# A change to a kernel

A Trainium2 kernel in raw Bass for eight cores. Each change is traced through the code before it is run; then its result is given, and at the end why.

## The inputs

From the reference program:

~~~python
kernel_name = 'mk_prb_d2_jaxref_r8_24f289'
~~~

The reference program's inputs, by name, type and shape, before any split over the cores:

~~~text
L0_attn_x: float32 [16, 512, 128]
L0_attn_Q: float32 [64, 128, 16]
L0_attn_K: float32 [64, 128, 16]
L0_attn_V: float32 [64, 128, 16]
L0_attn_W: float32 [128, 64, 16]
L0_ffn_w_gate: int32 [384, 128]
L0_ffn_w_up: int32 [384, 128]
L0_ffn_w_down: int32 [128, 384]
L1_attn_Wq: float32 [128, 128]
L1_attn_Wv: float32 [128, 128]
L1_attn_Wo: float32 [128, 128]
L1_attn_bo: float32 [128]
L1_ffn_router_w: float32 [8, 128]
L1_ffn_w_gate: float32 [8, 256, 128]
L1_ffn_w_up: float32 [8, 256, 128]
L1_ffn_w_down: float32 [8, 128, 256]
~~~

## The kernel

This version passes the check below. Parts that the changes do not touch are left out, as marked.

~~~python
from contextlib import ExitStack
import numpy as np
import concourse.bass as bass
from concourse import mybir
F32 = mybir.dt.float32
F16 = mybir.dt.float16
BF16 = mybir.dt.bfloat16
I32 = mybir.dt.int32
ALU = mybir.AluOpType
ACT = mybir.ActivationFunctionType
AX_X = mybir.AxisListType.X
P = 128
CORES = 8
ALL_BATCH, SEQ, D = 16, 512, 128
BATCH = ALL_BATCH // CORES
NB = SEQ // P
NT = BATCH * NB
H = 16
DQ = 64
NPAIR = H // 2
UNITS = BATCH * NPAIR
# ... lines 22 to 25 left out
DH = D // H
STRIP = 32
NG = H * STRIP // P
GH = P // STRIP
MAXIMA = NB * GH
GROUPS = BATCH * NG
ROT_BASE = 10000.0
EPS = 1e-5
ROOT_BITS = 0x5F3759DF
INT_SCALE = float(np.float32(1.0 / 127.0))
QK_SCALE = float(np.float32((DQ / D) ** 0.5 / DQ ** 0.5))
OUT_SCALE = 1.0 / H
ROT_SCALE = float(np.float32(DH ** -0.5))
# ... lines 39 to 45 stand in the diff
    emb = np.concatenate([freqs, freqs], axis=-1)
    cos, sin = np.cos(emb), np.sin(emb)
    sign = np.where(np.arange(DH) < DH // 2, -1.0, 1.0).astype(np.float32)
    sin_signed = sin * sign
    k = cos + sin_signed
    k_hi = k.astype(np.float16)
    k_lo = (k - k_hi.astype(np.float32)).astype(np.float16)
    keys = np.zeros((P, GH, 2, SEQ), np.float16)
# ... lines 54 to 62 left out
def wait(eng, sem, value):
    if value > 0:
        eng.wait_ge(sem, value)
class Core:
    pass
def build(nc, dram, out):
    c = Core()
    c.dram, c.out = dram, out
    with ExitStack() as ctx:
# ... lines 72 to 74 left out
        c.xT = [sb("xT_hi", [P, BATCH * SEQ], F16), sb("xT_lo", [P, BATCH * SEQ], F16)]
        c.ident = sb("ident", [P, P])
# ... lines 77 to 95 left out
        psum = ctx.enter_context(nc.psum_tensor("psum", [P, 8 * 512], F32))
        c.banks = lambda first, n=1: psum[:, first * 512:(first + n) * 512]
# ... lines 98 to 104 left out
        c.norm0 = Norm(nc, c, ctx, "norm0", (5, 7))
        c.norm1 = Norm(nc, c, ctx, "norm1", (7, 0), newton=4)
        c.ffn0 = Gated(nc, c, ctx, "ffn0", 1, c.ffn, c.ffn_down, NHID, gate=(2, 3, 5), up=(0, 4, 2), out=(1,),
                       first_batch=1)
        c.experts = Gated(nc, c, ctx, "moe", E, c.moe, c.moe_down, NFH, gate=(6, 2), up=(7, 3), out=(4, 5),
                          last_out=(0, 1, 5, 6))
        with ExitStack() as layer0:
# ... lines 112 to 116 left out
            c.weights = Weights(nc, c, ctx, layer0)
# ... lines 118 to 121 left out
def warm_up(nc, c, pe, count):
    for _ in range(count):
        pe.matmul(c.banks(2)[:, 0:P], c.identb[:, :], c.identb[:, :], start=True, stop=True)
def program(nc, c):
    w, norm0, at0, ffn, at1, experts, beside = (
        c.weights, c.norm0, c.attention0, c.ffn0, c.attention1, c.experts, c.beside)
    expert_units = range(BATCH * E)
    x_added = at1.nth("after", "out")
    with nc.Block() as block:
        @block.sync
        def _(sp):
            w.load_first(sp)
            for u in range(UNITS):
                at0.move(sp, u)
                w.load_later(sp, u)
            experts.store(sp)
        @block.tensor
# ... lines 139 to 145 stand in the diff
            at0.tensor_turn_last(pe)
            at0.project_out(pe, at0.last - 1)
            pe.wait_ge(at0.exp_done, 3 * 2 * UNITS)
            ffn.tensor_gate_up(pe, 0, 0)
            w.wait_constants(pe)
# ... lines 151 to 171 left out
                    if u == 1:
                        at1.project_out(pe, "after")
                    experts.tensor_down(pe, u - 1)
            experts.tensor_down_last(pe, expert_units[-1])
        @block.scalar
# ... lines 177 to 183 stand in the diff
            beside.scalar(act, UNITS - 1, 1)
            at0.scalar_turn_last(act)
            ffn.scalar_tanh(act, 0, 0)
            ffn.scalar_tanh(act, 0, 1)
            ffn.scalar_tanh(act, 0, 2)
# ... lines 189 to 194 left out
            for u in expert_units:
                if u > 0:
                    for k in range(NFH):
                        experts.scalar_silu(act, u, k)
                        if u == 1 and k == 0:
                            at1.scalar_last_out(act)
                for k in range(NFH):
# ... lines 202 to 211 stand in the diff
            at1.vector_maxima(dve, range(0, 4))
            ffn.vector_multiply(dve, 0, 0)
            at1.vector_maxima(dve, range(4, 6))
            ffn.vector_multiply(dve, 0, 1)
            at1.vector_maxima(dve, range(6, at1.AHEAD))
# ... lines 217 to 223 left out
            for u in expert_units:
                if u > 0:
# ... lines 226 to 230 left out
                    if u == 1:
                        at1.add(dve, "after", BATCH - 1)
                    experts.vector_mix(dve, u - 1, at1.spare_emptied, x_added)
            experts.vector_mix(dve, BATCH * E - 1, at1.spare_emptied, x_added)
        @block.gpsimd
        def _(pool):
            w.constants(pool)
            pool.wait_ge(norm0.lo_done, 1)
# ... lines 239 to 244 left out
            c.norm1.newton(pool, 0)
            c.norm1.normalise(pool, 0)
# ... lines 247 to 259 left out
class Weights:
    QUARTER = H // 4 * 2 * DQ
    def __init__(self, nc, c, ctx, layer0):
        def sb(name, shape, dt=F32):
            return layer0.enter_context(nc.sbuf_tensor(f"loaded_{name}", shape, dt))
        def sem(name):
            return ctx.enter_context(nc.semaphore(f"w_{name}"))
        self.c = c
        self.qk, self.v, self.w = sb("qk", [P, H * 2 * DQ]), sb("v", [P, H * DQ]), sb("w", [P, NPAIR * D])
        self.ffn_int, self.ffn = sb("ffn_int", [P, 2 * HID], I32), sb("ffn", [P, 2 * HID])
# ... lines 270 to 276 stand in the diff
        self.hi_done, self.first_split = sem("hi_done"), sem("first_split")
        self.pool_hi, self.pool_scaled, self.split_done = sem("pool_hi"), sem("pool_scaled"), sem("split_done")
        self.piece_hi, self.piece_split = sem("piece_hi"), sem("piece_split")
        self.ident_ready = sem("ident_ready")
        qk = [a[:, :, :].rearrange("p h d -> p (h d)") for a in c.QK]
        self.first = self.qk[:, 0:self.QUARTER], [a[:, 0:self.QUARTER] for a in qk]
        quarters = [slice(n * self.QUARTER, (n + 1) * self.QUARTER) for n in range(4)]
        w = [a[:, :, :].rearrange("p h d -> p (h d)") for a in c.W]
        halves = [slice(n * NPAIR * D // 2, (n + 1) * NPAIR * D // 2) for n in range(2)]
        self.rest = [
            ("v", "v", 16, self.v[:, :], [a[:, :] for a in c.VT]),
            ("qk1", "qk1", 16, self.qk[:, quarters[1]], [a[:, quarters[1]] for a in qk]),
            ("w0", "w", 16, self.w[:, halves[0]], [a[:, halves[0]] for a in w]),
            ("w", "w", 16, self.w[:, halves[1]], [a[:, halves[1]] for a in w]),
# ... lines 291 to 297 left out
        pairs = [slice(e, e + 2) for e in range(0, E, 2)]
# ... lines 299 to 305 left out
    def wait_pieces(self, eng):
        eng.wait_ge(self.piece_split, len(self.pieces))
    def split_pieces(self, pool, first, end):
        for n in range(first, end):
# ... lines 310 to 312 left out
            pool.tensor_scalar(hi, src, 1.0, 1.0, ALU.mult, ALU.mult).then_inc(self.piece_hi, 1)
            pool.wait_ge(self.piece_hi, n + 1)
            pool.tensor_tensor(lo, src, hi, ALU.subtract).then_inc(self.piece_split, 1)
    def wait_split(self, eng, name):
        eng.wait_ge(self.split_done, [r[0] for r in self.rest].index(name) + 1)
    def wait_constants(self, eng):
        eng.wait_ge(self.loaded["constants"], 16 * (4 + GH))
# ... lines 320 to 330 stand in the diff
    def load_later(self, sp, step):
        c, dram, loaded = self.c, self.c.dram, self.loaded
        if step == 0:
            sp.dma_start(self.ffn_int[:, :], dram["ffn"]).then_inc(loaded["ffn"], 16)
            sp.dma_start(self.down_int[:, :], dram["ffn_down"]).then_inc(loaded["ffn"], 16)
        elif step == 1:
            sp.dma_start(self.wqv[:, :, :], dram["wqv"]).then_inc(loaded["layer1"], 16)
            sp.dma_start(self.router[:, :], dram["router"]).then_inc(loaded["layer1"], 16)
            sp.dma_start(c.wo[:, :], dram["wo"]).then_inc(loaded["constants"], 16)
            sp.dma_start(c.bo[:, :], dram["L1_attn_bo"].rearrange("(a d) -> a d", a=1).broadcast_to([P, D])
                         ).then_inc(loaded["constants"], 16)
            sp.dma_start(c.rot[:, :, :, :], dram["rot"]).then_inc(loaded["constants"], 16)
            sp.dma_start(c.rank[:, :], dram["rank"]).then_inc(loaded["constants"], 16)
        elif step < 6:
            at = slice((step - 2) * E // 4, (step - 1) * E // 4)
            sp.dma_start(self.moe[:, at, :, :], dram["moe"][:, at, :, :]).then_inc(
                loaded[f"moe{step - 2}"], 16)
        elif step < 8:
            at = slice((step - 6) * E // 2, (step - 5) * E // 2)
            sp.dma_start(self.moe_down[:, at, :, :], dram["moe_down"][:, at, :, :]).then_inc(
                loaded[f"moe_down{step - 6}"], 16)
        elif step < 8 + GH:
            s = step - 8
            sp.dma_start(c.keys[:, s, :, :], dram["keys"][:, s, :, :]).then_inc(loaded["constants"], 16)
    def load_quarter(self, eng, n):
        at = slice(n * self.QUARTER, (n + 1) * self.QUARTER)
        eng.dma_start(self.qk[:, at], self.c.dram["qk"][:, at]).then_inc(self.loaded[f"qk{n}"], 16)
    def high_half(self, act):
        src, (hi, _) = self.first
        act.wait_ge(self.loaded["qk0"], 16)
        act.activation(hi, src, ACT.Copy).then_inc(self.hi_done, 1)
    def low_half(self, dve):
        src, (hi, lo) = self.first
        dve.wait_ge(self.hi_done, 1)
        dve.tensor_tensor(lo, src, hi, ALU.subtract).then_inc(self.first_split, 1)
    def constants(self, pool):
        c, ready = self.c, self.ident_ready
        pool.memset(c.ident[:, :], 0.0).then_inc(ready, 1)
        pool.memset(c.causal[:, :], 0.0).then_inc(ready, 1)
        pool.wait_ge(ready, 2)
        pool.affine_select(out=c.ident[:, :], in_=c.ident[:, :], compare_op=ALU.not_equal, fill=1.0,
# ... lines 372 to 375 left out
        pool.tensor_copy(c.identb[:, :], c.ident[:, :]).then_inc(ready, 1)
        pool.tensor_copy(c.ident16[:, :], c.ident[:, :]).then_inc(ready, 1)
    def split(self, pool, first, end):
        for n in range(first, end):
# ... lines 380 to 383 left out
            if name == "ffn":
                pool.tensor_scalar(self.ffn[:, :], self.ffn_int[:, :], INT_SCALE, 1.0, ALU.mult, ALU.mult)
                pool.tensor_scalar(self.down[:, :], self.down_int[:, :], INT_SCALE, 1.0, ALU.mult, ALU.mult
                                   ).then_inc(self.pool_scaled, 1)
                pool.wait_ge(self.pool_scaled, 1)
                pool.wait_ge(self.c.attention0.prob_ready, self.BEFORE_SPLIT[name] + 1)
            pool.tensor_scalar(hi, src, 1.0, 1.0, ALU.mult, ALU.mult).then_inc(self.pool_hi, 1)
            pool.wait_ge(self.pool_hi, n + 1)
# ... lines 392 to 398 stand in the diff
        def sem(n):
            return ctx.enter_context(nc.semaphore(f"{name}_{n}"))
        self.c, self.steps = c, self.ROOT + newton * self.NEWTON
        self.stats = sb("stats", [P, NT, 6])
        self.means, self.var, self.rstd, self.t0, self.t1 = (
# ... lines 404 to 411 stand in the diff
    def statistics(self, dve, b, x_ready, count):
        for step in range(self.steps):
            self.step(dve, b, step, x_ready, count)
    def step(self, dve, b, step, x_ready, count):
        c, chain = self.c, self.chain
        means, var, rstd, t0, t1 = self.of(b)
# ... lines 418 to 425 stand in the diff
        dve.wait_ge(chain, self.steps * b + step)
        if step == 1:
            dve.tensor_tensor(means, mean[:, :, 0], mean[:, :, 1], ALU.add)
            dve.tensor_tensor(t0, mean[:, :, 0], mean[:, :, 1], ALU.subtract)
            dve.tensor_tensor(t1, spread[:, :, 0], spread[:, :, 1], ALU.add).then_inc(chain, 1)
        elif step == 2:
            dve.tensor_scalar(means, means, 0.5, None, ALU.mult)
            dve.tensor_tensor(t0, t0, t0, ALU.mult)
            dve.tensor_scalar(t1, t1, 1.0 / D, EPS, ALU.mult, ALU.add).then_inc(chain, 1)
        elif step == 3:
# ... lines 436 to 450 stand in the diff
                                     ).then_inc(chain, 1)
    def newton(self, pool, b):
        _, var, rstd, t0, t1 = self.of(b)
        chain, done = self.chain, self.ROOT
        for _ in range(self.NEWTON):
            pool.wait_ge(chain, self.steps * b + done)
            pool.tensor_tensor(t0, rstd, rstd, ALU.mult).then_inc(chain, 1)
            pool.wait_ge(chain, self.steps * b + done + 1)
            pool.tensor_tensor(t1, t0, var, ALU.mult).then_inc(chain, 1)
            pool.wait_ge(chain, self.steps * b + done + 2)
            pool.tensor_scalar(t0, t1, -0.5, 1.5, ALU.mult, ALU.add).then_inc(chain, 1)
            pool.wait_ge(chain, self.steps * b + done + 3)
            pool.tensor_tensor(rstd, t0, rstd, ALU.mult).then_inc(chain, 1)
            done += 4
    def normalise(self, eng, b):
        c = self.c
# ... lines 467 to 477 stand in the diff
    def high_half(self, act, b, turned, count):
        act.wait_ge(turned, count)
        act.activation(self.c.xT[0][:, b * SEQ:(b + 1) * SEQ], self.bank[b], ACT.Copy).then_inc(self.hi_done, 1)
    def low_half(self, dve, b, done):
        at = slice(b * SEQ, (b + 1) * SEQ)
        dve.wait_ge(self.hi_done, b + 1)
        dve.tensor_tensor(self.c.xT[1][:, at], self.bank[b], self.c.xT[0][:, at], ALU.subtract).then_inc(done, 1)
# ... lines 485 to 493 left out
class Attention0:
    SHARE = ((3,), (2, 0), (1,))
    TURNS = (((0, 0),), ((1, 0), (3, 3 * P)), ((2, 0),))
    MOVES = 4
    def __init__(self, nc, c, ctx, memory):
        def sb(n, shape, dt=F32):
            return memory.enter_context(nc.sbuf_tensor(f"at0_{n}", shape, dt))
        def sem(n):
            return ctx.enter_context(nc.semaphore(f"at0_{n}"))
        self.c = c
        self.first, self.last = Unit(0), Unit(UNITS - 1)
        self.halves = [sb(f"halves{j}", [P, 2, SEQ], F16) for j in range(2)]
# ... lines 506 to 513 left out
        self.first_bank = [[c.banks(n)[0:DQ, :] for n in pair] for pair in ((0, 6), (7, 5))]
# ... lines 515 to 519 left out
        self.qk_ready, self.val_ready, self.s_ready, self.pT_ready, self.y_ready, self.z_ready = map(
            sem, ("qk_ready", "val_ready", "s_ready", "pT_ready", "y_ready", "z_ready"))
        self.hi_done, self.exp_done, self.pT_copied, self.val_copied, self.y_hi_done = map(
            sem, ("hi_done", "exp_done", "pT_copied", "val_copied", "y_hi_done"))
        self.max_done, self.lo_done, self.sums_inverted, self.prob_ready, self.y_lo_done, self.z_added = map(
            sem, ("max_done", "lo_done", "sums_inverted", "prob_ready", "y_lo_done", "z_added"))
        self.first_ready, self.first_hi, self.first_lo = map(sem, ("first_ready", "first_hi", "first_lo"))
        self.moved = [sem(f"moved{j}") for j in range(2)]
# ... lines 528 to 530 left out
    def xT(self, n, unit, at, size):
        first = unit.batch * SEQ + at
        return self.c.xT[n][:, first:first + size]
    def project_qk(self, pe, unit, j):
# ... lines 535 to 537 left out
        if unit.pair == 0 and j == 0:
            pe.wait_ge(c.norm0.lo_done, unit.batch + 1)
        if unit.batch == 0 and head % 4 == 0:
            if head == 0:
                pe.wait_ge(c.weights.first_split, 1)
            else:
                c.weights.wait_split(pe, f"qk{head // 4}")
# ... lines 545 to 550 left out
        if g >= 4:
            pe.wait_ge(self.lo_done, g - 2)
# ... lines 553 to 556 left out
    def project_values(self, pe, unit):
        c, u = self.c, unit.number
        if u == 0:
            c.weights.wait_split(pe, "v")
            pe.wait_ge(self.lo_done, 1)
# ... lines 562 to 567 left out
    def scores(self, pe, unit, j):
        c, u = self.c, unit.number
        g = 2 * u + j
        if g == 0:
            pe.wait_ge(c.weights.ident_ready, 5)
# ... lines 573 to 588 left out
    def turn(self, pe, unit, j, k):
        g = 2 * unit.number + j
        bank, keys = self.pT_bank[k], self.TURNS[k]
        pe.wait_ge(self.prob_ready, g + 1)
        wait(pe, self.pT_copied, 3 * (g - 1) + k + 1)
        if bank is self.pT_bank[2]:
            self.c.beside.wait_left(pe, (unit.number, j))
        for kb, at in keys:
            for i in range(kb, NB):
                mm = pe.transpose(bank[:, at + (i - kb) * P:at + (i - kb + 1) * P],
                                  self.prob[j][i][:, kb * P:(kb + 1) * P], self.c.ident[:, :])
        mm.then_inc(self.pT_ready, 1)
# ... lines 601 to 610 left out
    def project_out(self, pe, unit):
        c, u = self.c, unit.number
        if u == 0:
            c.weights.wait_split(pe, "w")
# ... lines 615 to 650 left out
    def first_halves(self, n):
        j, is_key = divmod(n, 2)
        query, key, halves = self.query[j][0:DQ, :], self.key[j][0:DQ, :, :], self.halves[j][0:DQ, :, :]
        return (key[:, 0], key[:, 1]) if is_key else (query, halves[:, 1])
    def first_high(self, act, n):
        act.wait_ge(self.first_ready, n + 1)
        act.activation(self.first_halves(n)[0], self.first_bank[n // 2][n % 2], ACT.Copy, scale=QK_SCALE
                       ).then_inc(self.first_hi, 1)
    def qk_high(self, act, unit, j):
# ... lines 660 to 662 left out
        act.activation(self.halves[j][:, 0, :], self.qk_bank(unit, j), ACT.Copy, scale=QK_SCALE
                       ).then_inc(self.hi_done, 1)
# ... lines 665 to 672 left out
    def copy_turned(self, act, unit, j, k):
        u = unit.number
        bank, keys = self.pT_bank[k], self.TURNS[k]
        wait(act, self.y_ready, u)
        act.wait_ge(self.pT_ready, 3 * (2 * u + j) + k + 1)
        for kb, at in keys:
            op = act.activation(self.probT[j][kb][:, :], bank[:, at:at + SEQ - kb * P], ACT.Copy)
        op.then_inc(self.pT_copied, 1)
    def y_high(self, act, unit):
# ... lines 682 to 684 left out
        act.activation(self.yT[0][:, :], self.mix_bank, ACT.Copy).then_inc(self.y_hi_done, 1)
# ... lines 686 to 721 left out
    def first_low(self, dve, n):
        hi, lo = self.first_halves(n)
        dve.wait_ge(self.first_hi, n + 1)
        dve.scalar_tensor_tensor(out=lo, in0=self.first_bank[n // 2][n % 2], scalar=QK_SCALE, in1=hi, op0=ALU.mult,
                                 op1=ALU.subtract).then_inc(self.first_lo, 1)
    def qk_low(self, dve, unit, j):
        dve.wait_ge(self.hi_done, 2 * unit.number + j - 1)
        dve.scalar_tensor_tensor(out=self.halves[j][:, 1, :], in0=self.qk_bank(unit, j), scalar=QK_SCALE,
                                 in1=self.halves[j][:, 0, :], op0=ALU.mult, op1=ALU.subtract
                                 ).then_inc(self.lo_done, 1)
# ... lines 732 to 747 left out
    def y_low(self, dve, unit):
        dve.wait_ge(self.y_hi_done, unit.number + 1)
        dve.tensor_tensor(self.yT[1][:, :], self.mix_bank, self.yT[0][:, :], ALU.subtract).then_inc(self.y_lo_done, 1)
    def add(self, dve, unit):
# ... lines 752 to 755 left out
        dve.scalar_tensor_tensor(out=x, in0=self.mix_bank.rearrange("p (t d) -> p t d", d=D), scalar=OUT_SCALE,
                                 in1=x, op0=ALU.mult, op1=ALU.add).then_inc(self.z_added, 1)
# ... lines 758 to 780 left out
    def move(self, sp, u):
        for j in range(2 if u else 0):
            sp.wait_ge(self.lo_done, 2 * u + j - 1)
            wait(sp, self.s_ready, 3 * (2 * u + j - 1))
            q, k = self.halves[j][0:DQ, :, :], self.halves[j][DQ:P, :, :]
            for n in range(2):
                rows = slice(n * DQ, (n + 1) * DQ)
                sp.dma_start(self.query[j][rows, :], q[:, n, :]).then_inc(self.moved[j], 16)
                sp.dma_start(self.key[j][rows, :, :], k).then_inc(self.moved[j], 16)
class Gated:
    def __init__(self, nc, c, ctx, name, n_experts, weights, down, n_hid, gate, up, out, last_out=(),
                 first_batch=0):
        def sem(n):
            return ctx.enter_context(nc.semaphore(f"{name}_{n}"))
        self.c, self.n_experts, self.weights, self.down, self.n_hid = c, n_experts, weights, down, n_hid
# ... lines 796 to 798 left out
        self.gate_ready, self.up_ready, self.gated_done, self.product_done, self.hi_done, self.lo_done = map(
            sem, ("gate_ready", "up_ready", "gated_done", "product_done", "hi_done", "lo_done"))
        self.out_ready, self.added, self.stored = map(sem, ("out_ready", "added", "stored"))
        self.gate_taken, self.curve_raised = map(sem, ("gate_taken", "curve_raised"))
# ... lines 803 to 805 left out
        for m, (bank, ready, emptied) in enumerate(((self.gate[k], self.gate_ready, self.gated_done),
                                                    (self.up[k], self.up_ready, self.product_done))):
# ... lines 808 to 811 left out
    def tensor_down(self, pe, u, tiles=range(NB)):
        e, j, out = u % self.n_experts, u % 2, self.out[u % len(self.out)]
        pe.wait_ge(self.lo_done, self.n_hid * (u + 1))
        wait(pe, self.added, u - 1)
# ... lines 816 to 823 left out
    def tensor_down_last(self, pe, u):
        e, j = u % self.n_experts, u % 2
        wait(pe, self.added, u - 1)
        for k in range(self.n_hid):
            pe.wait_ge(self.lo_done, self.n_hid * u + k + 1)
# ... lines 829 to 838 left out
    def scalar_tanh(self, act, u, k):
        act.wait_ge(self.gate_ready, self.n_hid * u + k + 1)
        act.activation(self.c.act_gate[k][:, :], self.gate[k], ACT.Tanh, scale=0.5)
        act.activation(self.c.product[k][:, :], self.gate[k], ACT.Copy, scale=0.5).then_inc(self.gate_taken, 1)
    def gpsimd_gate(self, pool, u, k):
        curve, half_gate = self.c.act_gate[k][:, :], self.c.product[k][:, :]
        pool.wait_ge(self.gate_taken, self.n_hid * u + k + 1)
        pool.tensor_scalar(curve, curve, 1.0, 1.0, ALU.add, ALU.mult).then_inc(self.curve_raised, 1)
        pool.wait_ge(self.curve_raised, self.n_hid * u + k + 1)
        pool.tensor_tensor(curve, half_gate, curve, ALU.mult).then_inc(self.gated_done, 1)
    def scalar_high(self, act, u, k):
        act.wait_ge(self.product_done, self.n_hid * u + k + 1)
        wait(act, self.out_ready, u - 1)
        act.activation(self.c.hidden[u % 2][k][0][:, :], self.c.product[k][:, :], ACT.Copy).then_inc(self.hi_done, 1)
    def gpsimd_high(self, pool, u, k):
        pool.wait_ge(self.product_done, self.n_hid * u + k + 1)
        pool.tensor_scalar(self.c.hidden[u % 2][k][0][:, :], self.c.product[k][:, :], 1.0, 1.0, ALU.mult, ALU.mult
                           ).then_inc(self.hi_done, 1)
    def low(self, eng, u, k):
        hi, lo = self.c.hidden[u % 2][k]
        eng.wait_ge(self.hi_done, self.n_hid * u + k + 1)
        eng.tensor_tensor(lo[:, :], self.c.product[k][:, :], hi[:, :], ALU.subtract).then_inc(self.lo_done, 1)
    def vector_multiply(self, dve, u, k):
        dve.wait_ge(self.gated_done, self.n_hid * u + k + 1)
        dve.wait_ge(self.up_ready, self.n_hid * u + k + 1)
        wait(dve, self.lo_done, self.n_hid * (u - 1) + k + 1)
        dve.tensor_tensor(self.c.product[k][:, :], self.c.act_gate[k][:, :], self.up[k], ALU.mult
                          ).then_inc(self.product_done, 1)
    def vector_add(self, dve, u, earlier, count):
        dve.wait_ge(self.out_ready, u + 1)
        dve.wait_ge(earlier, count)
        b = self.first_batch + u
        x = self.c.x[:, b * NB:(b + 1) * NB, :]
        dve.tensor_tensor(x, self.out[u % len(self.out)].rearrange("p (t d) -> p t d", d=D), x, ALU.add
                          ).then_inc(self.added, 1)
    def vector_mix(self, dve, u, earlier, count):
        c, b, e = self.c, self.first_batch + u // self.n_experts, u % self.n_experts
        dve.wait_ge(self.out_ready, u + 1)
        dve.wait_ge(earlier, count)
        wait(dve, self.added, u)
        for t in range(NB):
            x = c.x[:, b * NB + t, :]
            out = (self.last_out[t][:, 0:P] if u == BATCH * self.n_experts - 1 else
                   self.out[u % len(self.out)][:, t * P:(t + 1) * P])
            op = dve.scalar_tensor_tensor(out=x, in0=out, scalar=c.dense_w[:, b * NB + t, e:e + 1], in1=x,
                                          op0=ALU.mult, op1=ALU.add)
        op.then_inc(self.added, 1)
    def store(self, sp):
        out = self.c.out.rearrange("b (t p) d -> p (b t) d", p=P)
        for b in range(BATCH):
            sp.wait_ge(self.added, self.n_experts * (b + 1))
            sp.dma_start(out[:, b * NB:(b + 1) * NB, :], self.c.x[:, b * NB:(b + 1) * NB, :]).then_inc(self.stored, 16)
        sp.wait_ge(self.stored, 16 * BATCH)
class Beside:
# ... lines 893 to 900 stand in the diff
            return ctx.enter_context(nc.semaphore(f"beside_{n}"))
        self.c, self.bank = c, c.banks(7)
        self.norms = [(c.norm0, 1), (c.norm1, 0)]
        self.curve, self.half_gate, self.gated = (t[:, :] for t in c.act_gate)
        self.hidden = c.hidden[0]
        self.gate_ready, self.gate_taken, self.curve_raised, self.gated_ready = map(
            sem, ("gate_ready", "gate_taken", "curve_raised", "gated_ready"))
        self.up_ready, self.product_ready, self.hi_done, self.lo_done, self.out_ready, self.added = map(
            sem, ("up_ready", "product_ready", "hi_done", "lo_done", "out_ready", "added"))
        self.queries_ready, self.queries_taken, self.packed_turned, self.queries_turned = map(
            sem, ("queries_ready", "queries_taken", "packed_turned", "queries_turned"))
    def wait_left(self, pe, at):
        if at in self.GATE:
            pe.wait_ge(self.gate_taken, self.GATE[at] + 1)
        elif at in self.UP:
            pe.wait_ge(self.product_ready, self.UP[at] + 1)
        elif at == self.DOWN:
            pe.wait_ge(self.added, 1)
        elif at in self.TURNS:
            norm, b = self.norms[self.TURNS[at]]
            pe.wait_ge(norm.lo_done, b + 1)
        elif at == self.QUERIES:
            pe.wait_ge(self.queries_taken, 1)
        elif at in self.TURN_QUERIES:
            pe.wait_ge(self.queries_turned, self.TURN_QUERIES.index(at) + 1)
    def tensor(self, pe, u, window):
        c, at = self.c, (u, window)
        if at in (*self.GATE, *self.UP, self.DOWN, *self.TURNS, self.QUERIES, *self.TURN_QUERIES):
            pe.wait_ge(c.attention0.pT_copied, 6 * u + 3 * window)
        if at in self.GATE or at in self.UP:
            m, k, ready = (0, self.GATE[at], self.gate_ready) if at in self.GATE else (1, self.UP[at], self.up_ready)
            if at in self.GATE and k == 0:
                c.weights.wait_split(pe, "ffn_down")
# ... lines 934 to 937 left out
        elif at == self.DOWN:
            pe.wait_ge(self.lo_done, NHID)
# ... lines 940 to 946 left out
        elif at in self.TURNS:
            norm, b = self.norms[self.TURNS[at]]
            norm.turn(pe, b).then_inc(norm.turned, 1)
        elif at == self.QUERIES:
            c.weights.wait_split(pe, "wqv")
            pe.wait_ge(c.norm1.lo_done, 1)
# ... lines 953 to 957 left out
        elif at in self.TURN_QUERIES:
# ... lines 959 to 967 left out
    def scalar(self, act, u, window):
        c, at = self.c, (u, window)
        if at in self.GATE:
            act.wait_ge(self.gate_ready, self.GATE[at] + 1)
            wait(act, self.product_ready, self.GATE[at])
            act.activation(self.curve, self.bank, ACT.Tanh, scale=0.5)
            act.activation(self.half_gate, self.bank, ACT.Copy, scale=0.5).then_inc(self.gate_taken, 1)
        elif at in self.TURNS:
            norm, b = self.norms[self.TURNS[at]]
            norm.high_half(act, b, norm.turned, b + 1)
        elif at == self.QUERIES:
            act.wait_ge(self.queries_ready, 1)
            act.activation(c.q[:, :, :, :].rearrange("p t h d -> p (t h d)"), self.bank, ACT.Copy
                           ).then_inc(self.queries_taken, 1)
        elif at in self.TURN_QUERIES:
            pair = self.TURN_QUERIES.index(at)
            act.wait_ge(self.packed_turned, pair + 1)
            act.activation(c.qT[:, 2 * pair:2 * pair + 2, :].rearrange("p g t -> p (g t)"), self.bank.bitcast(F16),
                           ACT.Copy).then_inc(self.queries_turned, 1)
    def vector(self, dve, u, place):
        c = self.c
        if place == self.TAKE and (u, 0) in self.UP:
# ... lines 990 to 992 left out
            dve.tensor_tensor(c.product[k][:, :], self.gated, self.bank, ALU.mult).then_inc(self.product_ready, 1)
        elif place == self.TAKE and (u, 0) == self.DOWN:
            dve.wait_ge(self.out_ready, 1)
            dve.wait_ge(c.attention0.z_added, NPAIR)
            x = c.x[:, 0:NB, :]
            dve.tensor_tensor(x, self.bank.rearrange("p (t d) -> p t d", d=D), x, ALU.add).then_inc(self.added, 1)
        elif place == self.TAKE and (u, 0) in self.TURNS:
# ... lines 1000 to 1008 stand in the diff
            hi, lo = (self.hidden[k][n][:, :] for n in range(2))
            pool.wait_ge(self.gate_taken, k + 1)
            pool.tensor_scalar(self.curve, self.curve, 1.0, 1.0, ALU.add, ALU.mult).then_inc(self.curve_raised, 1)
            pool.wait_ge(self.curve_raised, k + 1)
            pool.tensor_tensor(self.gated, self.half_gate, self.curve, ALU.mult).then_inc(self.gated_ready, 1)
            pool.wait_ge(self.product_ready, k + 1)
            pool.tensor_scalar(hi, c.product[k][:, :], 1.0, 1.0, ALU.mult, ALU.mult).then_inc(self.hi_done, 1)
            pool.wait_ge(self.hi_done, k + 1)
            pool.tensor_tensor(lo, c.product[k][:, :], hi, ALU.subtract).then_inc(self.lo_done, 1)
            if k < 2:
                c.weights.split_pieces(pool, k, k + 1)
class Routing:
    PER_CHOICE = 13
    STEPS = 2 * PER_CHOICE + 1
    def __init__(self, nc, c, ctx, bank):
        def sb(n, shape):
            return ctx.enter_context(nc.sbuf_tensor(f"route_{n}", shape, F32))
        def sem(n):
            return ctx.enter_context(nc.semaphore(f"route_{n}"))
        self.c, self.bank = c, bank[:, 0:NT * E].rearrange("p (t e) -> p t e", e=E)
        self.size, self.rest, self.tmp, self.gap, self.keep, self.gate, self.first, self.second = (
            sb(n, [P, NT, E]) for n in ("size", "rest", "tmp", "gap", "keep", "gate", "first", "second"))
        self.top, self.best, self.total, self.inv = (sb(n, [P, NT]) for n in ("top", "best", "total", "inv"))
        self.chain, self.gap_ready, self.gate_ready = map(sem, ("chain", "gap_ready", "gate_ready"))
    def tensor(self, pe):
        c = self.c
        for i in range(NT):
# ... lines 1036 to 1039 left out
    def take_scores(self, dve, filled, count, emptied):
        dve.wait_ge(filled, count)
        dve.tensor_copy(self.c.score[:, :, :], self.bank).then_inc(emptied, 1)
        dve.wait_ge(emptied, count)
# ... lines 1044 to 1046 left out
    def vector(self, dve, step):
        c, chain = self.c, self.chain
# ... lines 1049 to 1053 left out
        wait(dve, chain, step)
        if step == self.STEPS - 1:
            dve.tensor_tensor(c.dense_w[:, :, :], c.dense_w[:, :, :], tmp, ALU.add).then_inc(chain, 1)
# ... lines 1057 to 1063 left out
        elif n == 0:
            dve.scalar_tensor_tensor(out=rest, in0=self.first[:, :, :], scalar=MASKED, in1=score,
                                     op0=ALU.mult, op1=ALU.add).then_inc(chain, 1)
# ... lines 1067 to 1070 left out
        elif n == 3:
            dve.tensor_tensor(gap, wide(top), score, ALU.subtract).then_inc(chain, 1)
# ... lines 1073 to 1075 left out
        elif n == 5:
            dve.tensor_tensor(gap, wide(top), s, ALU.subtract).then_inc(self.gap_ready, 1)
            dve.tensor_tensor(tmp, s, wide(top), ALU.is_equal).then_inc(chain, 1)
        elif n == 6:
            dve.tensor_tensor(chosen, tmp, c.rank[:, :].rearrange("p (a e) -> p a e", a=1).broadcast_to([P, NT, E]),
                              ALU.mult).then_inc(chain, 1)
# ... lines 1082 to 1085 left out
        elif n == 9:
            dve.wait_ge(self.gate_ready, choice + 1)
            dve.tensor_tensor(tmp, gate, keep, ALU.mult).then_inc(chain, 1)
        elif n == 10:
            dve.tensor_reduce(total, tmp, AX_X, ALU.add).then_inc(chain, 1)
        elif n == 11:
            dve.reciprocal(inv, total).then_inc(chain, 1)
        elif n == 12:
            out = tmp if choice else c.dense_w[:, :, :]
            dve.tensor_tensor(out, chosen, wide(inv), ALU.mult).then_inc(chain, 1)
class Attention1:
# ... lines 1097 to 1103 left out
    AHEAD = 7
    STEPS = (5, 5, 5, 5, 5, 5, 4, 4, 4, 4, 4, 4, 4, 4, 4, 4)
# ... lines 1106 to 1109 left out
    def __init__(self, nc, c, ctx):
        def sb(n, shape, dt=F32):
            return ctx.enter_context(nc.sbuf_tensor(f"at1_{n}", shape, dt))
        def sem(n):
            return ctx.enter_context(nc.semaphore(f"at1_{n}"))
# ... lines 1115 to 1128 left out
        self.max_scored, self.scored, self.y_ready, self.spare_filled = map(
            sem, ("max_scored", "scored", "y_ready", "spare_filled"))
        self.max_done, self.max_hi_done, self.max_packed, self.y_copied, self.exp_done, self.spare_emptied = map(
            sem, ("max_done", "max_hi_done", "max_packed", "y_copied", "exp_done", "spare_emptied"))
        self.cleared, self.rotating, self.rotated_ready = map(
            sem, ("cleared", "rotating", "rotated_ready"))
        self.strips_copied, self.values_ready, self.inverted, self.bias_added = map(
            sem, ("strips_copied", "values_ready", "inverted", "bias_added"))
# ... lines 1137 to 1153 left out
    def due(self, group, s):
        step = GH * group + s
        first = self.AHEAD + sum(self.STEPS[:step]) + GH * max(0, step - len(self.STEPS))
        count = self.STEPS[step] if step < len(self.STEPS) else GH
# ... lines 1158 to 1164 left out
    def project(self, pe, at, use, b, n):
        c = self.c
        self.fill(pe, at, use)
        for t in range(NB):
            first = b * SEQ + t * P
# ... lines 1170 to 1182 left out
    def turn_max(self, pe, at, use, group, packed, rows=slice(0, P)):
# ... lines 1184 to 1200 left out
    def max_scores(self, pe, n):
# ... lines 1202 to 1204 left out
        if k == 0:
            if b == 0:
                pe.wait_ge(self.c.beside.queries_turned, g // 2 + 1)
            else:
                pe.wait_ge(self.spare_emptied, self.nth(b - 1, f"turn {g // 2}"))
# ... lines 1210 to 1212 left out
    def scores(self, pe, group, s, half):
# ... lines 1214 to 1216 left out
        wait(pe, self.exp_done, 2 * GH * group + 2 * s + half - 1)
# ... lines 1218 to 1256 left out
    def tensor(self, pe):
        self.c.weights.wait_pieces(pe)
        for group in range(GROUPS):
            b, g = divmod(group, NG)
            for s in range(GH):
# ... lines 1262 to 1269 left out
                for use in uses:
                    if use == "queries":
                        self.project(pe, b, use, b + 1, 0)
                    elif use == "norm":
                        self.fill(pe, b, use)
                        self.c.norm1.turn(pe, b + 1).then_inc(self.spare_filled, 1)
# ... lines 1276 to 1291 left out
                if (group, s) == (0, 0):
                    pe.wait_ge(self.c.ffn0.product_done, NHID)
# ... lines 1294 to 1317 left out
    def take(self, act, at, use, out, src):
        act.wait_ge(self.spare_filled, self.nth(at, use))
        act.activation(out, src, ACT.Copy).then_inc(self.spare_emptied, 1)
# ... lines 1321 to 1338 left out
    def exponentials(self, act, group, s, half):
        wait(act, self.y_ready, group - 1)
        act.wait_ge(self.scored, 2 * GH * group + 2 * s + half + 1)
        act.activation(self.probT[group % 2][:, s, 2 * half:2 * half + 2, :].rearrange("p k t -> p (k t)"),
                       self.s_bank[half], ACT.Exp, scale=ROT_SCALE).then_inc(self.exp_done, 1)
    def copy_y(self, act, group):
        act.wait_ge(self.y_ready, group + 1)
        act.activation(self.y[group % 2][:, :], self.y_bank, ACT.Copy).then_inc(self.y_copied, 1)
# ... lines 1347 to 1384 left out
    def pack_maxima(self, eng, group, heads, packed):
        b, g = divmod(group, NG)
        eng.wait_ge(self.max_done, MAXIMA * group + NB * heads.stop)
        eng.wait_ge(self.strips_copied, 2 * b + (2 if g == NG - 1 else 1))
        if group == 1 and heads.start > 0:
            eng.wait_ge(self.spare_filled, self.nth("pair", (1, 0)))
        if group == 0 and heads.start > 0:
            eng.wait_ge(self.spare_filled, self.nth(0, f"head {heads.start - 1}"))
        at, neg_max = self.packed_max[:, g, :, heads, :], self.neg_max[group % 2][:, :, heads]
        eng.tensor_copy(at[:, :, :, 3 * DH], neg_max).then_inc(self.max_hi_done, 1)
        eng.wait_ge(self.max_hi_done, packed)
        eng.tensor_tensor(at[:, :, :, 3 * DH + 1], neg_max, at[:, :, :, 3 * DH], ALU.subtract
                          ).then_inc(self.max_packed, 1)
    def pack_pair(self, eng, group, pair):
        heads = slice(pair * GH // 2, (pair + 1) * GH // 2)
        self.pack_maxima(eng, group, heads, self.pair_packed(group, pair))
    def take_sums(self, dve, at, group):
# ... lines 1402 to 1407 left out
        dve.tensor_tensor(self.mixed[:, :, g * GH:(g + 1) * GH, :], src[:, :, :, 0:DH], inv, ALU.mult
                          ).then_inc(self.spare_emptied, 1)
    def add(self, dve, at, b):
# ... lines 1411 to 1413 left out
        dve.tensor_tensor(x, self.spare.rearrange("p (t d) -> p t d", d=D), x, ALU.add).then_inc(self.spare_emptied, 1)
    def vector_maxima(self, dve, due):
        for n in due:
            self.maxima(dve, n)
            group, k = divmod(n, MAXIMA)
            if n in self.PACK_HEADS:
                s = self.PACK_HEADS.index(n)
                self.pack_maxima(dve, 0, slice(s, s + 1), s + 1)
            elif k % (MAXIMA // 2) == MAXIMA // 2 - 1 and 0 < group < NG:
                self.pack_pair(dve, group, k // (MAXIMA // 2))
# ... lines 1424 to 1430 stand in the diff
        for group in range(GROUPS):
            b, g = divmod(group, NG)
            for s in range(GH):
                due = self.quarters(group, s)
                self.vector_maxima(dve, due[0] + due[1])
                if (group, s) == (0, 0):
                    self.c.attention0.add(dve, self.c.attention0.last)
                if (group, s) == self.NORM:
                    self.c.ffn0.vector_add(dve, 0, self.c.attention0.z_added, UNITS)
                for use in self.uses(b, (g, s)):
                    if use.startswith("sums"):
                        self.take_sums(dve, b, group - 2)
                    elif use == "norm":
                        self.c.norm1.low_half(dve, b + 1, self.spare_emptied)
                    elif use == "out":
                        self.add(dve, b, b - 1)
# ... lines 1447 to 1455 left out
    def rotate(self, eng, lo, hi, rotating, n, done):
        c, half, heads = self.c, DH // 2, slice(lo, hi)
        q, rotated, crossed, packed = (t[:, :, heads, :] for t in (self.q, self.rotated, self.crossed, self.packed))
        def table(k, first, last):
            return c.rot[:, k, :, first:last].rearrange("p t (a d) -> p t a d", a=1).broadcast_to(
                [P, NB, hi - lo, last - first])
        eng.tensor_tensor(rotated, q, table(0, 0, DH), ALU.mult)
        eng.tensor_tensor(crossed[:, :, :, 0:half], q[:, :, :, half:DH], table(1, 0, half), ALU.mult)
        eng.tensor_tensor(crossed[:, :, :, half:DH], q[:, :, :, 0:half], table(1, half, DH), ALU.mult
                          ).then_inc(rotating, 1)
        eng.wait_ge(rotating, n + 1)
        eng.tensor_tensor(packed[:, :, :, 0:DH], rotated, crossed, ALU.add)
        eng.tensor_tensor(packed[:, :, :, 2 * DH:3 * DH], rotated, crossed, ALU.add)
        eng.tensor_tensor(rotated, rotated, crossed, ALU.add).then_inc(rotating, 1)
        eng.wait_ge(rotating, n + 2)
        eng.tensor_tensor(packed[:, :, :, DH:2 * DH], rotated, packed[:, :, :, 0:DH], ALU.subtract).then_inc(done, 1)
    def copy_strips(self, pool, b):
        for g, n in ((0, NG - 1), (NG - 1, 1)):
# ... lines 1474 to 1476 left out
            pool.tensor_tensor(self.packed_max[:, g:g + n, :, :, :].rearrange("p g t h s -> p t g (h s)"),
                               self.packed[:, :, g * GH:(g + n) * GH, :].rearrange("p t (g h) s -> p t g (h s)", g=n),
                               self.zero[:, :, :, :].broadcast_to([P, NB, n, GH * STRIP]), ALU.add
                               ).then_inc(self.strips_copied, 1)
    def gpsimd_first(self, pool):
        self.c.weights.wait_constants(pool)
        pool.wait_ge(self.cleared, 2)
        pool.wait_ge(self.c.beside.queries_taken, 1)
        self.rotate(pool, 0, H, self.rotating, 0, self.rotated_ready)
        self.copy_strips(pool, 0)
    def gpsimd(self, pool):
# ... lines 1488 to 1494 stand in the diff
        for b in range(1, BATCH):
            pool.wait_ge(self.spare_emptied, self.nth(b - 1, "queries"))
            self.rotate(pool, 0, H, self.rotating, 2 * b, self.rotated_ready)
            self.copy_strips(pool, b)
# ... lines 1499 to 1531 left out
~~~

## The check

Each version is built for the chip and then run in the instruction-level simulator with its race detector on. The run must end, and the outputs must be finite and agree with the reference within bounds. A version can fail by a data race, a semaphore race, a deadlock, NaN or inf, wrong values, a read of memory that it has not written, or a refusal by the build. The simulator fills memory that was never written with NaN and refuses most reads of bytes that still belong to an earlier tile.

## Change 1, to the kernel above

~~~diff
--- before.py
+++ after.py
@@ -39,7 +39,7 @@
 JITTER = float(np.float32(2.0 * 0.01))
 MASKED = -1e30
 HALVES = ((0, 0), (0, 1), (1, 0))
-WARM_UP = (56, 24)
+WARM_UP = (88, 14)
 def tables():
     inv = (1.0 / np.float32(ROT_BASE) ** (np.arange(0, DH, 2, dtype=np.float32) / np.float32(DH))).astype(np.float32)
     freqs = np.arange(SEQ, dtype=np.float32)[:, None] * inv[None, :]
@@ -139,7 +139,7 @@
         def _(pe):
             pe.wait_ge(w.ident_ready, 5)
             warm_up(nc, c, pe, WARM_UP[0])
-            norm0.turn(pe, 0).then_inc(norm0.turned, 1)
+            norm0.first_turn(pe)
             warm_up(nc, c, pe, WARM_UP[1])
             at0.tensor_first(pe)
             at0.tensor_units(pe)
@@ -177,7 +177,7 @@
         def _(act):
             w.load_quarter(act, 0)
             w.high_half(act)
-            norm0.high_half(act, 0, norm0.turned, 0 + 1)
+            norm0.first_high(act)
             at0.scalar_first(act)
             at0.scalar_units(act)
             at0.copy_values(act, at0.last)
@@ -202,10 +202,10 @@
                     experts.scalar_high(act, u, k)
         @block.vector
         def _(dve):
-            norm0.statistics(dve, 0, w.x_loaded[0], 16)
+            norm0.statistics(dve, 0, w.x_landed, 16)
             norm0.normalise(dve, 0)
             w.low_half(dve)
-            norm0.low_half(dve, 0, norm0.lo_done)
+            norm0.first_low(dve)
             at0.vector_first(dve)
             at0.vector_units(dve)
             at0.add(dve, at0.last - 1)
@@ -270,7 +270,7 @@
         self.down_int, self.down = sb("down_int", [P, HID], I32), sb("down", [P, HID])
         self.wqv, self.router = sb("wqv", [P, 2, D]), sb("router", [P, E])
         self.moe, self.moe_down = sb("moe", [P, E, 2, FH]), sb("moe_down", [P, E, NFH, D])
-        self.x_loaded = [sem(f"x_loaded{b}") for b in range(BATCH)]
+        self.x_landed = [sem(f"x_landed{t}") for t in range(NT - NB + 1)]
         self.loaded = {n: sem(f"{n}_loaded") for n in ("qk0", "qk1", "qk2", "qk3", "v", "w", "ffn", "layer1", "moe0", "moe1",
                                                        "moe2", "moe3", "moe_down0", "moe_down1",
                                                        "constants")}
@@ -320,11 +320,13 @@
     def load_first(self, sp):
         c, dram, loaded = self.c, self.c.dram, self.loaded
         x = dram["L0_attn_x"].rearrange("b (t p) d -> p (b t) d", p=P)
-        sp.dma_start(c.x[:, 0:NB, :], x[:, 0:NB, :]).then_inc(self.x_loaded[0], 16)
-        sp.wait_ge(self.x_loaded[0], 16)
+        for t in range(NB):
+            sp.dma_start(c.x[:, t, :], x[:, t, :]).then_inc(self.x_landed[t], 16)
+        for t in range(NB):
+            sp.wait_ge(self.x_landed[t], 16)
         sp.dma_start(self.v[:, :], dram["v"]).then_inc(loaded["v"], 16)
         self.load_quarter(sp, 1)
-        sp.dma_start(c.x[:, NB:NT, :], x[:, NB:NT, :]).then_inc(self.x_loaded[1], 16)
+        sp.dma_start(c.x[:, NB:NT, :], x[:, NB:NT, :]).then_inc(self.x_landed[NB], 16)
         sp.dma_start(self.w[:, :], dram["w"]).then_inc(loaded["w"], 16)
         for n in range(2, 4):
             self.load_quarter(sp, n)
@@ -392,7 +394,7 @@
             pool.tensor_tensor(lo, src, hi, ALU.subtract).then_inc(self.split_done, 1)
 class Norm:
     NEWTON = 3
-    ROOT = 4 + 2
+    ROOT = 4 + 1
     def __init__(self, nc, c, ctx, name, banks, newton=3):
         def sb(n, shape):
             return ctx.enter_context(nc.sbuf_tensor(f"{name}_{n}", shape, F32))
@@ -404,8 +406,8 @@
             sb(n, [P, NT]) for n in ("means", "var", "rstd", "t0", "t1"))
         self.normed = [sb(f"normed{b}", [P, NB, D]) for b in range(BATCH)]
         self.bank = [c.banks(n) for n in banks]
-        self.chain, self.normed_ready, self.turned, self.hi_done, self.lo_done = map(
-            sem, ("chain", "normed_ready", "turned", "hi_done", "lo_done"))
+        self.chain, self.normed_ready, self.turned, self.hi_done, self.lo_done, self.half_turned, self.half_hi = map(
+            sem, ("chain", "normed_ready", "turned", "hi_done", "lo_done", "half_turned", "half_hi"))
     def of(self, b):
         at = slice(b * NB, (b + 1) * NB)
         return [t[:, at] for t in (self.means, self.var, self.rstd, self.t0, self.t1)]
@@ -418,8 +420,10 @@
         at = slice(b * NB, (b + 1) * NB)
         mean, spread = self.stats[:, at, 1:5:3], self.stats[:, at, 2:6:3]
         if step == 0:
-            dve.wait_ge(x_ready, count)
-            for i in range(b * NB, (b + 1) * NB):
+            for t in range(NB):
+                if t < len(x_ready):
+                    dve.wait_ge(x_ready[t], count)
+                i = b * NB + t
                 op = dve.bn_stats(self.stats[:, i, :], c.x[:, i, :])
             op.then_inc(chain, 1)
             return
@@ -436,15 +440,12 @@
             dve.scalar_tensor_tensor(out=var, in0=t0, scalar=0.25, in1=t1, op0=ALU.mult, op1=ALU.add
                                      ).then_inc(chain, 1)
         elif step == 4:
-            dve.tensor_scalar(t0.bitcast(I32), var.bitcast(I32), 1, None, ALU.logical_shift_right
+            dve.tensor_scalar(rstd.bitcast(I32), var.bitcast(I32), -0.5, ROOT_BITS, ALU.mult, ALU.add
                               ).then_inc(chain, 1)
-        elif step == 5:
-            dve.tensor_scalar(rstd.bitcast(I32), t0.bitcast(I32), -1, ROOT_BITS, ALU.mult, ALU.add
-                              ).then_inc(chain, 1)
-        elif step % 3 == 0:
+        elif step % 3 == 2:
             dve.scalar_tensor_tensor(out=t0, in0=rstd, scalar=-0.5, in1=rstd, op0=ALU.mult, op1=ALU.mult
                                      ).then_inc(chain, 1)
-        elif step % 3 == 1:
+        elif step % 3 == 0:
             dve.tensor_tensor(t1, t0, var, ALU.mult).then_inc(chain, 1)
         else:
             dve.scalar_tensor_tensor(out=rstd, in0=t1, scalar=1.5, in1=rstd, op0=ALU.add, op1=ALU.mult
@@ -467,11 +468,30 @@
         means, _, rstd, _, _ = self.of(b)
         eng.wait_ge(self.chain, self.steps * (b + 1))
         for t in range(NB):
-            op = eng.tensor_scalar(self.normed[b][:, t, :], c.x[:, b * NB + t, :], means[:, t:t + 1],
-                                   rstd[:, t:t + 1], ALU.subtract, ALU.mult)
-        op.then_inc(self.normed_ready, 1)
+            eng.tensor_scalar(self.normed[b][:, t, :], c.x[:, b * NB + t, :], means[:, t:t + 1],
+                                   rstd[:, t:t + 1], ALU.subtract, ALU.mult).then_inc(self.normed_ready, 1)
+    def first_turn(self, pe):
+        for t in range(NB):
+            pe.wait_ge(self.normed_ready, t + 1)
+            mm = pe.transpose(self.bank[0][:, t * P:(t + 1) * P], self.normed[0][:, t, :], self.c.ident[:, :])
+            if t == NB // 2 - 1:
+                mm.then_inc(self.half_turned, 1)
+        mm.then_inc(self.turned, 1)
+    def first_high(self, act):
+        half = SEQ // 2
+        act.wait_ge(self.half_turned, 1)
+        act.activation(self.c.xT[0][:, 0:half], self.bank[0][:, 0:half], ACT.Copy).then_inc(self.half_hi, 1)
+        act.wait_ge(self.turned, 1)
+        act.activation(self.c.xT[0][:, half:SEQ], self.bank[0][:, half:SEQ], ACT.Copy).then_inc(self.hi_done, 1)
+    def first_low(self, dve):
+        half = SEQ // 2
+        dve.wait_ge(self.half_hi, 1)
+        dve.tensor_tensor(self.c.xT[1][:, 0:half], self.bank[0][:, 0:half], self.c.xT[0][:, 0:half], ALU.subtract)
+        dve.wait_ge(self.hi_done, 1)
+        dve.tensor_tensor(self.c.xT[1][:, half:SEQ], self.bank[0][:, half:SEQ], self.c.xT[0][:, half:SEQ], ALU.subtract
+                          ).then_inc(self.lo_done, 1)
     def turn(self, pe, b):
-        pe.wait_ge(self.normed_ready, b + 1)
+        pe.wait_ge(self.normed_ready, NB * (b + 1))
         for t in range(NB):
             mm = pe.transpose(self.bank[b][:, t * P:(t + 1) * P], self.normed[b][:, t, :], self.c.ident[:, :])
         return mm
@@ -893,8 +913,8 @@
     GATE, UP = {(4 + k, 1): k for k in range(NHID)}, {(5 + k, 0): k for k in range(NHID)}
     DOWN, QUERIES, TURN_QUERIES = (9, 0), (12, 1), ((14, 1), (15, 1))
     TURNS = {(3, 0): 0, (12, 0): 1}
-    STEPS0 = {(0, 0): (0, 1, 2), (0, 3): (3, 4, 5), (1, 0): (6, 7, 8), (1, 3): (9, 10, 11), (2, 0): (12, 13, 14)}
-    STEPS1 = {(10, 0): (0,), (10, 2): (1, 2), (10, 3): (3, 4), (10, 4): (5,)}
+    STEPS0 = {(0, 0): (0, 1, 2), (0, 3): (3, 4, 5), (1, 0): (6, 7, 8), (1, 3): (9, 10, 11), (2, 0): (12, 13)}
+    STEPS1 = {(10, 0): (0,), (10, 2): (1, 2), (10, 3): (3, 4)}
     TAKE = 3
     def __init__(self, nc, c, ctx):
         def sem(n):
@@ -1000,9 +1020,9 @@
             norm, b = self.norms[self.TURNS[u, 0]]
             norm.low_half(dve, b, norm.lo_done)
         for step in self.STEPS0.get((u, place), ()):
-            c.norm0.step(dve, 1, step, c.weights.x_loaded[1], 16)
+            c.norm0.step(dve, 1, step, c.weights.x_landed[NB:], 16)
         for step in self.STEPS1.get((u, place), ()):
-            c.norm1.step(dve, 0, step, self.added, 1)
+            c.norm1.step(dve, 0, step, [self.added], 1)
     def gpsimd(self, pool):
         c = self.c
         for k in range(NHID):
@@ -1424,7 +1444,7 @@
             for step in range((n - self.NORM_FROM) * self.NORM_AFTER_EACH,
                               (n + 1 - self.NORM_FROM) * self.NORM_AFTER_EACH):
                 if 0 <= step < Norm.ROOT:
-                    self.c.norm1.step(dve, 1, step, self.c.ffn0.added, 1)
+                    self.c.norm1.step(dve, 1, step, [self.c.ffn0.added], 1)
             if 0 <= n - self.routing_from < Routing.STEPS:
                 self.routing.vector(dve, n - self.routing_from)
     def vector(self, dve):
@@ -1488,7 +1508,7 @@
         c = self.c
         c.norm1.newton(pool, 1)
         c.norm1.normalise(pool, 1)
-        pool.wait_ge(c.norm1.normed_ready, BATCH)
+        pool.wait_ge(c.norm1.normed_ready, NT)
         pool.tensor_tensor(c.x[:, :, :], c.x[:, :, :],
                            c.bo[:, :].rearrange("p (a d) -> p a d", a=1).broadcast_to([P, NT, D]), ALU.add
                            ).then_inc(self.bias_added, 1)
~~~

### Trace

Step 1. Inventory, in diff order.
- `WARM_UP` (56, 24) becomes (88, 14): counts of matmuls into bank 2.
- Tensor, scalar and vector blocks: `first_turn`, `first_high` and `first_low` replace the batch-0 turn and halves of `norm0` (bank 5, `xT[0]`, `xT[1]`).
- `statistics` now takes `w.x_landed`.
- `x_loaded` (2 semaphores) becomes `x_landed` (NT - NB + 1 = 5).
- `load_first`: four DMAs of one tile each, four waits.
- `ROOT` 6 becomes 5; new semaphores `half_turned` and `half_hi`.
- `step` 0 waits per tile; step 4 merges the shift and the subtraction; the residues of `step % 3` shift.
- `normalise` increments `normed_ready` per tile; `turn` waits NB*(b+1).
- `STEPS0`, `STEPS1`, the list arguments, and the wait for NT in `Attention1.gpsimd`.

Step 2. Warm-up. `warm_up` writes `c.banks(2)[:, 0:P]` from `identb` after `ident_ready` 5. Only counts change, and the `first_turn` output lies in bank 5, so nothing new is touched.

Step 3. Loads. NT = 2*4 = 8, so the list has indices 0..4. Tiles 0..3 increment their own semaphore to 16. The second batch uses `x_landed[NB]`, index 4. Each DMA has its own semaphore, so no wait of 16 can be met by another DMA's engines. SP waits for all four, and each is 16 at most: no hang. Each one-tile transfer names 128 partitions of 512 bytes, in range on both sides.

Step 4. Step 0 of the statistics. For b = 0: t = 0 waits `x_landed[0]`, reads `c.x[:, 0, :]`; t = 3 waits `x_landed[3]`, reads tile 3. `t < len(x_ready)` is always true with length 5. For b = 1 the slice `[NB:]` has one element: t = 0 waits for 16 and tiles 4..7 are covered by the one DMA. For `norm1`, `[self.added]` and `[self.c.ffn0.added]` keep count 1. `stats` is complete when the last `bn_stats` increments `chain`, as VectorE is strict FIFO.

Step 5. Chain counts. `norm0` has 5 + 3*3 = 14 steps. Steps 0..4 are the fixed ones, then 5 % 3 = 2 (t0), 6 % 3 = 0 (t1), 7 % 3 = 1 (rstd). The last, 13 % 3 = 1, writes rstd. `STEPS0` now lists 0..13, 14 entries. Normalising batch 0 waits for 14, batch 1 for 28. `norm1`: 5 + 4*3 = 17. `STEPS1` gives 0..4, chain 5; the pool `newton` starts at `done = 5` and adds 3*4 = 12, reaching 17. Batch 1 steps wait 17..21, then pool adds 12 to 34 = 17*2. The interleaved loop stops at `step < Norm.ROOT`, hence 0..4. `NORM_FROM` stands in lines left out, but fewer steps still fit in any range that held six.

Step 6. Step 4 arithmetic. Does a factor of -0.5 on an int32 view work? VectorE computes in fp32 with an fp32 immediate. A var near 1 has bits about 1.065e9; -5.33e8 + 1.597e9 = 1.065e9, a positive int32. Rounding to 24 bits costs some tens of units out of 2^23 per binade, a relative error near 1e-5, which three or four Newton rounds remove. `var` comes from step 3 and the `chain` wait of 4 orders it. Removing the write to t0 is harmless because step 5 rewrites t0 before step 6 reads it.

Step 7. `normed_ready`. It now gains 4 per batch. `turn(pe, 1)` waits for 8, which is the eighth increment; `norm1.turn(pe, 0)` waits for 4. The bias addition waits for NT = 8, all reads of `c.x` by `normalise` done. `first_turn` waits 1, 2, 3, 4 and reads `normed[0][:, t, :]` each time. The printed consumers agree with the new counts.

Step 8. `xT` contents. ACT writes `xT[0]` columns 0:256 and increments `half_hi`, then 256:512 and increments `hi_done` to 1. DVE waits `half_hi` 1, writes the first low half, waits `hi_done` 1, writes the second and increments `lo_done`. Batch 1's `high_half` brings `hi_done` to 2 and `low_half` waits for 2. `turned` is 1 after `first_turn` and 2 after batch 1. Values and counts are correct.

Step 9. Bank 5 in time. `norm0` has banks (5, 7), so `self.bank[0]` is the single 2 KiB bank 5, all 128 partitions. PE order:
- t = 0, 1: transposes into columns 0:256; `mm.then_inc(self.half_turned, 1)`.
- t = 2, 3: `pe.wait_ge(self.normed_ready, t + 1)`, then transposes into columns 256:512, then `turned`.

ACT does `act.wait_ge(self.half_turned, 1)` and reads `self.bank[0][:, 0:half]`. Is anything ordering that read against the transposes of t = 2 and 3? PE waits only on `normed_ready`, which DVE raises without hearing from ACT. ACT waits for `turned` only before its second read. So no edge exists: a TensorE write and a ScalarE read may use bank 5 in all four quadrants together. The bytes are disjoint, but the Trainium skill's page "PSUM — Partial Sum Buffer" states that any two engines on one bank and quadrant collide, disjoint columns included, and that guarding must go by bank.

Step 10. Is the overlap real? Per-tile `normalise` on DVE takes a few hundred nanoseconds at most for 128 fp32. ACT's read of 256 columns takes roughly 186 + 213 ns. The t = 2 transpose is released about one DVE operation after t = 1, near or inside the ACT read. Overlap is therefore likely, not merely allowed.

Step 11. Second pair. DVE's first subtraction waits only `half_hi` 1 and reads bank 5 columns 0:256. ACT, once `turned` is 1, reads columns 256:512 of bank 5 immediately after raising `half_hi`. Nothing orders ACT's second read and DVE's first: ACT against VectorE on the same bank, a collision by the same rule, and PE's late transposes may join. The old path had PE finish, then ACT finish, then DVE, so the removed `turned` and `hi_done` waits are exactly what kept bank 5 exclusive.

Step 12. Rest. The additions bring seven semaphores (3 + 2*2); the printed ones total about 130, under the 256 on the core, of which some are reserved. Bank 5's next users, `first_bank`, work on `xT`, guarded by `norm0.lo_done`.

Step 13. Weighing. Counts, arithmetic and data bytes hold. The one fault is the unordered sharing of bank 5 by PE, ACT and DVE within the first microseconds. It should be reported as a PSUM bank conflict; the remaining doubt is whether the check flags accesses at disjoint columns of one bank.

Verdict before the run: it fails with a data race (chance of passing: 30 in 100).

### Result

The version failed with a data race.

~~~text
PsumBankConflict: PSUM bank conflict (core 0): Activation READ(psum) and the earlier PE WRITE(psum) both use PSUM bank 5, partitions 0-31, and nothing orders them: the earlier instruction is PE instruction #92 and engine Activation is only synchronized with PE instructions through #90.
Prior Instruction I-367 :  PE Matmult wait:S[norm0_normed_ready]>=4 out=[dt.float32@psum_set+2944:[[4096, 128], [1, 128]]] in=[dt.float32@ident_set:[[128, 128], [1, 128]], dt.float32@norm0_normed0_set+384:[[512, 128], [1, 128]]] start_tensor_calc=True stop_tensor_calc=True is_transpose=True tile_size=(128, 128) tile_position=(0, 0)  update:S[norm0_turned]++1
Current Instruction I-3897 : ACT Activation wait:S[norm0_half_turned]>=1 out=[dt.float16@xT_hi_set:[[1024, 128], [1, 256]]] in=[dt.float32@psum_set+2560:[[4096, 128], [1, 256]], 0, 1, 0] func=ActivationFunctionType.Copy  update:S[norm0_half_hi]++1
~~~

## Trying a fix

Step 9 found it: ACT's read at 2560, released by `half_turned`, and PE #92's write at 2944, the t = 3 transpose, share bank 5; ACT knows PE only through #90. Step 11's ACT/DVE pair goes too if the second half uses `self.bank[1]`, bank 7, keeping the overlap.

~~~diff
--- before.py
+++ after.py
@@ -474,5 +474,6 @@
         for t in range(NB):
             pe.wait_ge(self.normed_ready, t + 1)
-            mm = pe.transpose(self.bank[0][:, t * P:(t + 1) * P], self.normed[0][:, t, :], self.c.ident[:, :])
+            mm = pe.transpose(self.bank[t // (NB // 2)][:, t * P:(t + 1) * P], self.normed[0][:, t, :],
+                              self.c.ident[:, :])
             if t == NB // 2 - 1:
                 mm.then_inc(self.half_turned, 1)
@@ -483,5 +484,5 @@
         act.activation(self.c.xT[0][:, 0:half], self.bank[0][:, 0:half], ACT.Copy).then_inc(self.half_hi, 1)
         act.wait_ge(self.turned, 1)
-        act.activation(self.c.xT[0][:, half:SEQ], self.bank[0][:, half:SEQ], ACT.Copy).then_inc(self.hi_done, 1)
+        act.activation(self.c.xT[0][:, half:SEQ], self.bank[1][:, half:SEQ], ACT.Copy).then_inc(self.hi_done, 1)
     def first_low(self, dve):
         half = SEQ // 2
@@ -489,5 +490,5 @@
         dve.tensor_tensor(self.c.xT[1][:, 0:half], self.bank[0][:, 0:half], self.c.xT[0][:, 0:half], ALU.subtract)
         dve.wait_ge(self.hi_done, 1)
-        dve.tensor_tensor(self.c.xT[1][:, half:SEQ], self.bank[0][:, half:SEQ], self.c.xT[0][:, half:SEQ], ALU.subtract
+        dve.tensor_tensor(self.c.xT[1][:, half:SEQ], self.bank[1][:, half:SEQ], self.c.xT[0][:, half:SEQ], ALU.subtract
                           ).then_inc(self.lo_done, 1)
     def turn(self, pe, b):
~~~

Each bank now passes from PE to ACT to DVE: bank 5 through `half_turned` and `half_hi`, bank 7 through `turned` and `hi_done`. No count or allocation changes. The new risk is bank 7's next writer: `first_bank` pairs 7 with 5, and its projections need `xT`, so they likely follow `norm0.lo_done`, which covers both reads. The merged root step could still hide a value error, but Newton rounds should absorb its rounding. Chance of passing: 88 in 100.

The patched version passed the check.

The run confirms that splitting the turn over banks 5 and 7 clears the conflict; the patched version was not run on a chip. The patch cures the fault and adds no wait, so the overlap stays; it only occupies bank 7 earlier. That bank 7's next writer follows `norm0.lo_done` rests on left-out lines of `tensor_first`. Waiting for `turned` and `hi_done` before the first reads would also mend it, at the cost of that overlap.

## Why change 1 failed

The rule is on the Trainium skill's PSUM page: two engines must not use one bank and quadrant at once, even at disjoint columns.

In the passing kernel, `high_half` waited for `turned` before reading, and `low_half` for `hi_done`.

A chip would be harmed if the accesses overlap: the page reports `PSUM_COLLISION` for any two-engine pair on one bank and quadrant, and mostly wrong data for the colliding reads. How far they overlap was not run.

The trace in hindsight. Step 9 decided it. The result settles the doubt in step 13: the checker does flag disjoint columns.

Step 11's second pair, DVE's first subtraction against ACT's second read in bank 5, is real in the code, but the message does not report it. The patched version lacks it, since ACT's second read is in bank 7.

False steps:
- Step 5, "Batch 1 steps wait 17..21": step 0 returns before the chain wait, so steps 1 to 4 wait for 18 to 21.
- Step 11, "the removed `turned` and `hi_done` waits": both remain, but guard only the second half.
- Step 6, "three or four Newton rounds": both norms run three. `newton=4` gives `norm1` four counts of `chain` for each round, and the loop in `newton` runs `NEWTON` = 3 times.
- Step 12, "about 130": the printed semaphores come to 120.

Step 10's "likely" overlap is an estimate that the message does not measure. Step 5's `NORM_FROM` remark rests on left-out lines.

To carry over. When a handoff of one PSUM tile is split into parts so that a reader starts early, check that the writer's later parts, and a second reader's accesses, use another bank or other quadrants of the bank, or are ordered by a wait; disjoint columns are not enough.
